# A change to a kernel

A Trainium2 kernel in raw Bass. Each change is traced through the code before it is run; then its result is given, and at the end why.

## The inputs

From the reference program:

~~~python
kernel_name = 'mk_flamingo_gated_d2_seqx_r8_5a30d8'
~~~

The reference program's inputs, by name, type and shape:

~~~text
x: float32 [4, 256, 256]
ctx_2048: float32 [4, 256, 256]
g_xattn: float32 [2]
g_ffn: float32 [2]
L0_xattn_Wq: float32 [256, 256]
L0_xattn_bq: float32 [256]
L0_xattn_Wkv: float32 [256, 512]
L0_xattn_bkv: float32 [512]
L0_xattn_Wp: float32 [256, 256]
L0_xattn_bp: float32 [256]
L0_ffn_router_weight: float32 [32, 256]
L0_ffn_e_bias: float32 [32]
L0_ffn_Wg: float32 [32, 176, 256]
L0_ffn_Wu: float32 [32, 176, 256]
L0_ffn_Wd: float32 [32, 256, 176]
L0_ffn_sWg: float32 [352, 256]
L0_ffn_sWu: float32 [352, 256]
L0_ffn_sWd: float32 [256, 352]
L1_ffn_gate_w: float32 [256, 32]
L1_ffn_wg: float32 [32, 256, 96]
L1_ffn_wu: float32 [32, 256, 96]
L1_ffn_wd: float32 [32, 96, 256]
L1_ffn_sg: float32 [256, 192]
L1_ffn_su: float32 [256, 192]
L1_ffn_sd: float32 [192, 256]
~~~

## The kernel

This version passes the check below. Parts that the changes do not touch are left out, as marked.

~~~python
from contextlib import ExitStack
import concourse.bass as bass
from concourse import mybir
F32 = mybir.dt.float32
F32R = mybir.dt.float32r
F16 = mybir.dt.float16
BF16 = mybir.dt.bfloat16
ALU = mybir.AluOpType
ACT = mybir.ActivationFunctionType
AX = mybir.AxisListType
P = 128
T = 1024
NT = T // P
D = 256
KD = D // P
BANK = 512
NH = T // BANK
HEADS0, HD0 = 16, 16
Q_PARTS = (0, 0, 0, 1, 1, 1, 2, 2)
# ... lines 20 to 25 stand in the diff
SMIN = 1e-8
BATCH, SEQ = 4, 256
HEADS1, HD1 = 8, 32
EXPERTS = 32
ROWS = P // EXPERTS
GROUPS, GTOP = 8, 4
BIG = 3.0e38
EPS = 1e-5
RING = 4
class Chain:
    def __init__(self, engine, done):
        self.engine, self.done, self.count = engine, done, 0
    def __call__(self, instruction):
        self.count += 1
        instruction.then_inc(self.done, 1)
        self.engine.wait_ge(self.done, self.count)
def build(nc, a, dbg=None):
    ctx = ExitStack()
    with ctx:
# ... lines 45 to 51 left out
        def bank16(b, dt):
            return bank(b).bitcast(dt)
# ... lines 54 to 56 left out
        ctxT = sb("ctxT", [P, KD, T])
        actT_hi = sb("actT_hi", [P, KD, T], F32R)
        actT_lo = sb("actT_lo", [P, KD, T], F32R)
        wp_raw = sb("wp_raw", [P, KD, D])
        wp_hi = sb("wp_hi", [P, KD, D], F32R)
        wp_lo = sb("wp_lo", [P, KD, D], F32R)
        rw_raw = sb("rw_raw", [P, 2, KD, EXPERTS])
        rw_hi = sb("rw_hi", [P, 2, KD, EXPERTS], F32R)
        rw_lo = sb("rw_lo", [P, 2, KD, EXPERTS], F32R)
        bp_b = sb("bp_b", [P, D])
        eb_b = sb("eb_b", [P, EXPERTS])
        gates = sb("gates", [P, 4])
        tgate = sb("tgate", [P, 4])
        ident = sb("ident", [P, P])
        ident16 = sb("ident16", [P, P], F16)
        identb = sb("identb", [P, P], BF16)
        sv = sb("sv", [P, KD])
        out_scale = sb("out_scale", [P, KD])
        v16 = sb("v16", [P, NT, D], BF16)
        osb = sb("osb", [P, NT, D])
        stats = sb("stats", [P, NT, 6])
        mv = sb("mv", [P, NT, 2])
        rstd = sb("rstd", [P, NT])
        half = sb("half", [P, NT])
        comb_p = sb("comb_p", [P, T])
# ... lines 82 to 98 stand in the diff
            wkv_hi = sb("wkv_hi", [P, KD, 2 * D], F32R, prep)
            wkv_lo = sb("wkv_lo", [P, KD, 2 * D], F32R, prep)
            bq_b = sb("bq_b", [P, D], F32, prep)
            bk_b = sb("bk_b", [P, D], F32, prep)
            bv_c = sb("bv_c", [P, KD], F32, prep)
            tok = sb("tok", [P, NT, D], F32, prep)
            tok2 = sb("tok2", [P, NT, D], F32, prep)
            q_rows = sb("q_rows", [P, NT * HEADS0, PAIRS, HD0], BF16, prep)
            amax = sb("amax", [P, NT * HEADS0], F32, prep)
            step_of = sb("step_of", [P, NT * HEADS0], F32, prep)
# ... lines 109 to 115 stand in the diff
        nmax = sb("nmax", [P, 2])
        esum = sb("esum", [P, HEADS0, NT])
        rden = sb("rden", [P, 2, NT])
        wraw = sb("wraw", [P, RING, 3 * D])
        whi = sb("whi", [P, RING, 3 * D], F32R)
        wlo = sb("wlo", [P, RING, 3 * D], F32R)
        h_hi = sb("h_hi", [P, 2, T], F32R)
        h_lo = sb("h_lo", [P, 2, T], F32R)
        kspace = kflat.bitcast(F32)
        qspace = qstack[:, :, :].rearrange("p a n -> p (a n)").bitcast(F32)
        taken = {"k": 0, "q": 0}
        def view(which, n):
            space, at = (kspace, taken["k"]) if which == "k" else (qspace, taken["q"])
            taken[which] = at + n
            return space[:, at:at + n]
        s_g = view("k", T)
        u_c = view("k", T)
        h_f = view("k", T)
        yT = view("k", KD * T).rearrange("p (k t) -> p k t", k=KD)
# ... lines 135 to 160 left out
        def norm_stats(dve, step, src, done):
            for t in range(NT):
                step(dve.bn_stats(stats[:, t, :], src[:, t, :])) if t == NT - 1 else \
                    dve.bn_stats(stats[:, t, :], src[:, t, :])
            for t in range(NT):
                last = dve.bn_aggr(mv[:, t, :], stats[:, t, :])
            last.then_inc(done, 1)
        def norm_rstd(pool, step, stats_ready, done):
            pool.wait_ge(stats_ready, 1)
            step(pool.tensor_scalar(rstd[:, :], mv[:, :, 1], 1.0, EPS, ALU.mult, ALU.add))
            pool.tensor_tensor(rstd[:, :], rstd[:, :], half[:, :], ALU.pow).then_inc(done, 1)
        def norm_apply(dve, rstd_ready, done):
            dve.wait_ge(rstd_ready, 1)
            for t in range(NT):
                dve.tensor_scalar(xn[:, t, :], x[:, t, :], mv[:, t, 0:1], rstd[:, t:t + 1],
                                  ALU.subtract, ALU.mult).then_inc(done, 1)
        c1 = {n: sem("c1_" + n) for n in (
            "dve", "pool", "act", "ident", "wkv_hi", "wkv_lo", "wq_hi", "wq_lo", "ctx_hi", "ctx_lo", "stats",
            "rstd", "xn", "k_ps", "k_sb", "v_ps", "v_sb", "x_ps", "x_hi", "x_lo", "q_ps", "q_sb",
            "k_hat", "k_high", "k_rest", "k_mid", "k_low", "k_rows", "q_hat", "q_high", "q_rest", "q_mid", "q_low",
            "q_rows", "st_ps", "st_a", "st_d", "vi", "vt_ps", "v16", "late")}
        STACK_ON_ACT = [i % 5 in (0, 2, 4) for i in range(2 * HEADS0)]
# ... lines 183 to 188 stand in the diff
        def over_dims(v):
            return v.unsqueeze(2).to_broadcast([P, NT * HEADS0, HD0])
        def stack_out(copy, i):
            dst = (kstack, qstack)[i // HEADS0]
            return copy(dst[:, i % HEADS0, :], bank16(6 + i % 2, BF16))
        with nc.Block() as block:
            @block.sync
            def _(sp):
                for k in range(KD):
                    sp.dma_start(ctxT[:, k, :], a["ctxT"][k * P:(k + 1) * P, :]).then_inc(ld["ctxT"], 16)
                sp.dma_start(x[:, :, :], a["x"].rearrange("(n p) d -> p n d", p=P)).then_inc(ld["x"], 16)
                sp.dma_start(wq_raw, a["Wq"].rearrange("(k p) n -> p k n", p=P)).then_inc(ld["wq"], 16)
                sp.dma_start(ctok[:, :, :], a["ctx"].rearrange("(n p) d -> p n d", p=P)).then_inc(ld["ctok"], 16)
                sp.dma_start(wp_raw[:, :, :], a["Wp"].rearrange("(k p) n -> p k n", p=P)).then_inc(ld["wp"], 16)
                sp.dma_start(rw_raw[:, :, :, :], a["rw"].rearrange("l (k p) n -> p l k n", p=P)).then_inc(ld["rw"], 16)
            @block.gpsimd
            def _(pool):
                step = Chain(pool, c1["pool"])
                pool.memset(half[:, :], -0.5)
                step(pool.memset(ident[:, :], 0.0))
                step(pool.affine_select(out=ident[:, :], in_=ident[:, :], compare_op=ALU.not_equal, fill=1.0,
                                        base=0, pattern=[[-1, P]], channel_multiplier=1))
                pool.tensor_copy(ident16[:, :], ident[:, :]).then_inc(c1["ident"], 1)
                pool.tensor_copy(identb[:, :], ident[:, :]).then_inc(c1["ident"], 1)
                pool.wait_ge(c1["wkv_hi"], 1)
                pool.tensor_tensor(wkv_lo[:, :, :], wkv_raw, wkv_hi[:, :, :].bitcast(F32),
                                   ALU.subtract).then_inc(c1["wkv_lo"], 1)
                norm_rstd(pool, step, c1["stats"], c1["rstd"])
# ... lines 217 to 235 stand in the diff
                act.dma_start(bk_b[:, :], a["bk"].partition_broadcast(P)).then_inc(ld["b"], 16)
                act.dma_start(bv_c[:, :], a["bv"]).then_inc(ld["b"], 16)
                act.dma_start(bq_b[:, :], a["bq"].partition_broadcast(P)).then_inc(ld["b"], 16)
                act.dma_start(bp_b[:, :], a["bp"].partition_broadcast(P)).then_inc(ld["b"], 16)
                act.dma_start(eb_b[:, :], a["e_bias"].partition_broadcast(P)).then_inc(ld["b"], 16)
                act.dma_start(gates[:, 0:2], a["g_xattn"].partition_broadcast(P)).then_inc(ld["g"], 16)
                act.dma_start(gates[:, 2:4], a["g_ffn"].partition_broadcast(P)).then_inc(ld["g"], 16)
                act.wait_ge(ld["wkv"], 16)
                act.activation(wkv_hi[:, :, :], wkv_raw, ACT.Copy).then_inc(c1["wkv_hi"], 1)
                act.wait_ge(ld["ctxT"], 32)
                for k in range(KD):
                    act.activation(actT_hi[:, k, :], ctxT[:, k, :], ACT.Copy).then_inc(c1["ctx_hi"], 1)
                act.wait_ge(ld["wq"], 16)
                act.activation(wq_hi[:, :, :], wq_raw, ACT.Copy).then_inc(c1["wq_hi"], 1)
                act.wait_ge(ld["g"], 32)
                act.activation(tgate[:, :], gates[:, :], ACT.Tanh)
                act.wait_ge(ld["b"], 80)
                for c in range(KD):
                    for n in range(NH):
                        u = c * NH + n
                        act.wait_ge(c1["v_ps"], u + 1)
                        act.activation(vT[:, c, n * BANK:(n + 1) * BANK], bank(2 + u % 2), ACT.Identity,
                                       bias=bv_c[:, c:c + 1]).then_inc(c1["v_sb"], 1)
                for k in range(KD):
                    for n in range(NH):
                        u = k * NH + n
                        act.wait_ge(c1["x_ps"], u + 1)
                        act.activation(actT_hi[:, k, n * BANK:(n + 1) * BANK], bank(4 + u % 2),
                                       ACT.Copy).then_inc(c1["x_hi"], 1)
                act.wait_ge(c1["k_hat"], 1)
                act.activation(k_rows[:, :, 0, :], tokh, ACT.Copy).then_inc(c1["k_high"], 1)
                act.wait_ge(ld["wp"], 16)
                act.activation(wp_hi[:, :, :], wp_raw[:, :, :], ACT.Copy).then_inc(c1["late"], 1)
                act.wait_ge(ld["rw"], 16)
# ... lines 270 to 292 stand in the diff
                for k in range(KD):
                    dve.wait_ge(c1["ctx_hi"], k + 1)
                    dve.tensor_tensor(actT_lo[:, k, :], ctxT[:, k, :], actT_hi[:, k, :].bitcast(F32),
                                      ALU.subtract).then_inc(c1["ctx_lo"], 1)
                dve.wait_ge(ld["x"], 16)
                norm_stats(dve, step, x, c1["stats"])
                dve.wait_ge(ld["b"], 80)
                def evacuate(u, ps, sb_, bias_b):
                    dve.wait_ge(ps, u + 1)
                    dve.tensor_tensor(tok[:, 2 * u:2 * u + 2, :],
# ... lines 303 to 309 stand in the diff
                    step(dve.tensor_scalar(step_of[:, :], amax[:, :], 1.0 / QMAX, SMIN, ALU.mult, ALU.max))
                    step(dve.reciprocal(inv[:, :], step_of[:, :]))
                    if scale != 1.0:
                        step(dve.tensor_scalar(inv[:, :], inv[:, :], scale, None, ALU.mult))
                    step(dve.tensor_tensor(tokh2, tokh, over_dims(inv[:, :]), ALU.mult))
                    step(dve.tensor_scalar(tokh2, tokh2, ROUND, ROUND, ALU.add, ALU.subtract))
                    dve.tensor_tensor(tokh, tokh2, over_dims(step_of[:, :]), ALU.mult).then_inc(c1[name + "_hat"], 1)
                def lower_parts(rows, mid, low, name):
                    dve.wait_ge(c1[name + "_high"], 1)
                    dve.tensor_tensor(tokh2, tokh, rows[:, :, 0, :], ALU.subtract).then_inc(c1[name + "_rest"], 1)
                    dve.wait_ge(c1[name + "_mid"], 1)
                    dve.tensor_tensor(rows[:, :, low, :], tokh2, rows[:, :, mid, :],
                                      ALU.subtract).then_inc(c1[name + "_low"], 1)
                for u in range(2):
                    evacuate(u, c1["k_ps"], c1["k_sb"], bk_b)
                norm_apply(dve, c1["rstd"], c1["xn"])
                for u in range(2, NT // 2):
                    evacuate(u, c1["k_ps"], c1["k_sb"], bk_b)
                dve.wait_ge(c1["k_sb"], NT // 2)
                for k in range(KD):
                    for n in range(NH):
                        u = k * NH + n
                        dve.wait_ge(c1["x_hi"], u + 1)
# ... lines 333 to 339 stand in the diff
                step(dve.tensor_scalar(sv[:, :], vmax[:, :], 1.0 / QMAX, SMIN, ALU.mult, ALU.max))
                step(dve.reciprocal(vinv[:, :], sv[:, :]))
                for c in range(KD):
                    step(dve.tensor_scalar(vT[:, c, :], vT[:, c, :], vinv[:, c:c + 1], ROUND, ALU.mult, ALU.add))
                dve.tensor_scalar(out_scale[:, :], sv[:, :], 1.0 / PMAX, None, ALU.mult)
                dve.tensor_scalar(viT, vT, ROUND, None, ALU.subtract).then_inc(c1["vi"], 1)
                for u in range(NT // 2):
                    evacuate(u, c1["q_ps"], c1["q_sb"], bq_b)
                dve.wait_ge(c1["q_sb"], NT // 2)
                def stacks(first, last):
                    for i in range(first, last):
# ... lines 351 to 364 stand in the diff
                    for u in range(NT // 2):
                        if u >= 2:
                            pe.wait_ge(sb_, u - 1)
                        for j in range(2):
                            tt = slice((2 * u + j) * P, (2 * u + j + 1) * P)
                            for k in range(KD):
                                last = mm3(pe, bank(u % 2)[:, j * D:(j + 1) * D], actT_hi[:, k, tt],
                                           actT_lo[:, k, tt], w_hi[:, k, 0:D], w_lo[:, k, 0:D],
                                           start=k == 0, stop=k == KD - 1)
                        last.then_inc(ps, 1)
                pe.wait_ge(c1["wkv_lo"], 1)
                pe.wait_ge(c1["ctx_lo"], KD)
                project_tokens(wkv_hi, wkv_lo, c1["k_ps"], c1["k_sb"])
                for c in range(KD):
                    for n in range(NH):
                        u = c * NH + n
                        if u >= 2:
                            pe.wait_ge(c1["v_sb"], u - 1)
                        cols = slice(D + c * P, D + (c + 1) * P)
                        cut = slice(n * BANK, (n + 1) * BANK)
                        for k in range(KD):
                            last = mm3(pe, bank(2 + u % 2), wkv_hi[:, k, cols], wkv_lo[:, k, cols],
                                       actT_hi[:, k, cut], actT_lo[:, k, cut], start=k == 0, stop=k == KD - 1)
                        last.then_inc(c1["v_ps"], 1)
                pe.wait_ge(c1["ident"], 2)
                pe.wait_ge(c1["xn"], NT)
                for k in range(KD):
                    for n in range(NH):
                        u = k * NH + n
                        if u >= 2:
                            pe.wait_ge(c1["x_lo"], u - 1)
                        for j in range(BANK // P):
                            last = pe.transpose(bank(4 + u % 2)[:, j * P:(j + 1) * P],
                                                xn[:, n * (BANK // P) + j, k * P:(k + 1) * P], ident[:, :])
                        last.then_inc(c1["x_ps"], 1)
# ... lines 400 to 414 stand in the diff
                pe.wait_ge(c1["vi"], 1)
                for c in range(KD):
                    for t in range(NT):
                        last = pe.transpose(bank16(2 + c, BF16)[:, t * P:(t + 1) * P],
                                            viT[:, c, t * P:(t + 1) * P], identb[:, :])
# ... lines 420 to 425 stand in the diff
        if dbg == 1:
# ... lines 427 to 433 stand in the diff
            body(0, True, False)
            with engine.Fori(1, turns - 1) as turn:
                body(turn, False, False)
            body(turns - 1, False, True)
        wt = {layer: [sem(f"w_ld{layer}_{i}") for i in range(RING)] for layer in range(2)}
        TILES = {0: a["wffn0"].shape[0], 1: a["wffn1"].shape[0]}
        with nc.Block() as block:
            @block.sync
            def _(sp):
                for j in range(RING):
                    sp.dma_start(wraw[:, j, :], a["wffn0"][j]).then_inc(wt[0][j], 16)
            @block.tensor
            def _(pe):
                def scores(s, head):
                    s_now, u = s
                    z = 2 * (u % 2)
                    for n in range(NH):
                        last = pe.matmul(bank(z + n),
                                         qstack[:, :, :].rearrange("p a n -> p (a n)")[:, bass.ds(s_now * P, P)],
                                         kflat[:, bass.ds(head * T + n * BANK, BANK)],
                                         start=True, stop=True)
                    last.then_inc(c2["scores"], 1)
                def attend(turn, u):
                    s = turn * TURN + u
                    pe.wait_ge(c2["pT_act"], s + 1)
                    pe.wait_ge(c2["pT_dve"], s + 1)
                    head, qt = turn * 2 + u // NT, u % NT
                    for k in range(NT):
                        last = pe.matmul(bank(6 + (u // NT) % 2)[:, qt * HD0:(qt + 1) * HD0], pT[:, u % 2, k, :],
                                         v16[:, k, bass.ds(head * HD0, HD0)], start=k == 0, stop=k == NT - 1)
                    last.then_inc(c2["out_ps"], 1)
                def body(turn, first, last_turn):
                    for u in range(TURN):
                        s = turn * TURN + u
                        if first and u == 0:
                            for v in range(2):
                                scores((v, v), 0)
                        if not (last_turn and u >= TURN - 2):
                            pe.wait_ge(c2["exp"], s + 1)
                            scores((s + 2, u), turn * 2 + (u + 2) // NT)
                        pe.wait_ge(c2["p16"], s + 1)
# ... lines 475 to 481 stand in the diff
                        if not (first and u == 0):
                            if (u - 1) % NT == 0 and not first:
                                pe.wait_ge(c2["out_sb"], turn * 2 + (u - 1) // NT - 1)
                            attend(turn, u - 1)
                    if last_turn:
                        attend(turn, TURN - 1)
                in_turns(pe, HEADS0 // 2, body)
            @block.scalar
            def _(act):
                def copy_out(turn, u):
                    act.wait_ge(c2["pT_a"], turn * TURN + u + 1)
                    act.activation(pT[:, u % 2, 0:ACT_TILES, :],
                                   bank16(4, F16)[:, 0:ACT_TILES * P].rearrange("p (k q) -> p k q", q=P),
                                   ACT.Copy, bias=-LIFT).then_inc(c2["pT_act"], 1)
                def body(turn, first, last_turn):
                    for u in range(TURN):
# ... lines 498 to 508 left out
                in_turns(act, HEADS0 // 2, body)
            @block.vector
            def _(dve):
                def copy_out(turn, u):
                    dve.wait_ge(c2["pT_d"], turn * TURN + u + 1)
                    dve.tensor_scalar(pT[:, u % 2, ACT_TILES:NT, :],
                                      bank16(5, F16)[:, 0:(NT - ACT_TILES) * P].rearrange("p (k q) -> p k q", q=P),
                                      LIFT, None, ALU.subtract).then_inc(c2["pT_dve"], 1)
# ... lines 517 to 521 left out
                def head_out(turn, n):
# ... lines 523 to 525 left out
                    dve.tensor_tensor(osb[:, :, bass.ds(head * HD0, HD0)],
                                      bank(6 + n % 2)[:, 0:NT * HD0].rearrange("p (t d) -> p t d", t=NT),
                                      rden[:, n % 2, :].unsqueeze(2).to_broadcast([P, NT, HD0]),
                                      ALU.mult).then_inc(c2["out_sb"], 1)
# ... lines 530 to 547 left out
                in_turns(dve, HEADS0 // 2, body)
            @block.gpsimd
            def _(pool):
                def body(turn, first, last_turn):
                    for u in range(TURN):
# ... lines 553 to 557 left out
                        pool.tensor_scalar(p16[:, u % 2, :], e[:, u % 2, :], PMAX, LIFT, ALU.mult,
                                           ALU.add).then_inc(c2["p16"], 1)
                in_turns(pool, HEADS0 // 2, body)
        if dbg == 2:
            return
        def transposed(pe, src, ps, freed):
            for k in range(KD):
                for n in range(NH):
# ... lines 566 to 568 left out
                    for j in range(BANK // P):
                        last = pe.transpose(bank(4 + u % 2)[:, j * P:(j + 1) * P],
                                            src[:, n * (BANK // P) + j, k * P:(k + 1) * P], ident[:, :])
                    last.then_inc(ps, 1)
        def split_hi(act, ps, done, scale=None):
            for k in range(KD):
                for n in range(NH):
                    u = k * NH + n
                    act.wait_ge(ps, u + 1)
                    act.activation(actT_hi[:, k, n * BANK:(n + 1) * BANK], bank(4 + u % 2), ACT.Copy,
                                   scale=scale[:, k:k + 1] if scale is not None else 1.0).then_inc(done, 1)
        def split_lo(dve, hi_done, done, scale=None):
            for k in range(KD):
                for n in range(NH):
                    u = k * NH + n
                    cut = slice(n * BANK, (n + 1) * BANK)
                    dve.wait_ge(hi_done, u + 1)
                    if scale is None:
                        last = dve.tensor_tensor(actT_lo[:, k, cut], bank(4 + u % 2), actT_hi[:, k, cut].bitcast(F32),
                                                 ALU.subtract)
                    else:
                        last = dve.scalar_tensor_tensor(actT_lo[:, k, cut], bank(4 + u % 2), scale[:, k:k + 1],
                                                        actT_hi[:, k, cut].bitcast(F32), ALU.mult, ALU.subtract)
                    last.then_inc(done, 1)
        def router_product(pe, layer, out_bank, done):
            for t in range(NT):
                for k in range(KD):
                    tt = slice(t * P, (t + 1) * P)
                    last = mm3(pe, bank(out_bank)[:, t * EXPERTS:(t + 1) * EXPERTS], actT_hi[:, k, tt], actT_lo[:, k, tt],
                               rw_hi[:, layer, k, :], rw_lo[:, layer, k, :], start=k == 0, stop=k == KD - 1)
            last.then_inc(done, 1)
        def pick(dve, step, values, found, marked):
            for t in range(NT):
                last = dve.max(found[:, t, :], values[:, t, :])
            step(last)
            for t in range(NT):
                last = dve.match_replace(marked[:, t, :], found[:, t, :], values[:, t, :], -BIG)
            step(last)
        def combine(dve, step, scale, done):
            step(dve.tensor_tensor(chosen, chosen, score, ALU.mult))
            step(dve.tensor_reduce(den, chosen, AX.X, ALU.add))
            step(dve.tensor_scalar(den, den, 1e-20, None, ALU.add))
            step(dve.reciprocal(den, den))
            step(dve.tensor_tensor(chosen, chosen, den.unsqueeze(2).to_broadcast([P, NT, EXPERTS]), ALU.mult))
            dve.tensor_scalar(comb4, chosen.unsqueeze(3).to_broadcast([P, NT, EXPERTS, ROWS]), scale, None,
                              ALU.mult).then_inc(done, 1)
        def route0(dve, step, scores_ready, done):
            step(dve.memset(gpad[:, :, GROUPS:GROUPS + 4], BIG))
            dve.wait_ge(scores_ready, 1)
            step(dve.tensor_tensor(sfc, score, eb_b[:, :].unsqueeze(1).to_broadcast([P, NT, EXPERTS]), ALU.add))
# ... lines 619 to 629 left out
            step(dve.tensor_tensor(gpad[:, :, 0:GROUPS], t1, t2, ALU.add))
            pick(dve, step, gpad, top8, gout)
            step(dve.tensor_tensor(gmask, gout[:, :, 0:GROUPS], gpad[:, :, 0:GROUPS], ALU.not_equal))
            step(dve.tensor_tensor(chosen.rearrange("p t (g i) -> p (t g) i", g=GROUPS),
                                   sfc.rearrange("p t (g i) -> p (t g) i", g=GROUPS),
                                   gmask.rearrange("p t g -> p (t g)").unsqueeze(2).to_broadcast([P, NT * GROUPS, 4]),
                                   ALU.mult))
# ... lines 637 to 646 left out
        def combine_transposed(pe, ready, done):
            pe.wait_ge(ready, 1)
            flat = comb4.rearrange("p t e r -> p t (e r)")
            for t in range(NT):
                last = pe.transpose(bank(2 + t // 4)[:, (t % 4) * P:(t % 4 + 1) * P], flat[:, t, :], ident[:, :])
            last.then_inc(done, 1)
        def normalize_and_route(layer, name):
            c = {n: sem(f"{name}_{n}") for n in ("dve", "pool", "stats", "rstd", "xn", "x_ps", "x_hi", "x_lo", "route_ps",
                                                 "score", "comb", "comb_ps")}
            with nc.Block() as block:
# ... lines 657 to 660 left out
                def _(act):
# ... lines 662 to 666 left out
                    act.activation(comb_p[:, :], bank(2, 2), ACT.Copy)
# ... lines 668 to 681 left out
        def experts(layer, name):
# ... lines 683 to 697 left out
            with nc.Block() as block:
                @block.sync
                def _(sp):
                    def load(j, slot):
                        at = j if peeled(j) else sp.snap(j)
                        sp.wait_ge(c["w_lo"], j - RING + 1)
                        sp.dma_start(wraw[:, slot, :], weights[bass.ds(at, 1)].rearrange("a p n -> (a p) n")).then_inc(w_ld[slot], 16)
# ... lines 705 to 710 left out
                def _(pool):
                    def body(j, i, turn, _):
                        pool.wait_ge(c["w_hi"], j + 1)
                        pool.tensor_tensor(wlo[:, i, :], wraw[:, i, :], whi[:, i, :].bitcast(F32),
                                           ALU.subtract).then_inc(c["w_lo"], 1)
                    in_loop(pool, body)
                @block.scalar
                def _(act):
                    def weights_hi(j, i, n):
# ... lines 720 to 722 left out
                        act.activation(whi[:, i, :], wraw[:, i, :], ACT.Copy).then_inc(c["w_hi"], 1)
                    def body(j, i, turn, _):
                        for n in range(NH):
                            cut = slice(n * BANK, (n + 1) * BANK)
# ... lines 727 to 730 left out
                        for n in range(NH):
                            cut = slice(n * BANK, (n + 1) * BANK)
                            act.wait_ge(c["h"], j * NH + n + 1)
                            act.activation(h_hi[:, i % 2, cut], h_f[:, cut], ACT.Copy).then_inc(c["h_hi"], 1)
# ... lines 735 to 741 left out
                def _(dve):
                    def body(j, i, turn, is_routed):
                        for n in range(NH):
                            cut = slice(n * BANK, (n + 1) * BANK)
# ... lines 746 to 748 left out
                            if is_routed:
                                dve.tensor_tensor(u_c[:, cut], bank(6 + n), comb_p[:, cut], ALU.mult).then_inc(c["uc"], 1)
# ... lines 751 to 756 left out
                            dve.tensor_tensor(h_f[:, cut], s_g[:, cut], u_c[:, cut], ALU.mult).then_inc(c["h"], 1)
                        for n in range(NH):
                            cut = slice(n * BANK, (n + 1) * BANK)
                            dve.wait_ge(c["h_hi"], j * NH + n + 1)
                            dve.tensor_tensor(h_lo[:, i % 2, cut], h_f[:, cut], h_hi[:, i % 2, cut].bitcast(F32),
                                              ALU.subtract).then_inc(c["h_lo"], 1)
                    in_loop(dve, body)
                @block.tensor
                def _(pe):
                    def gate_up(j, i):
                        pe.wait_ge(c["w_lo"], j + 1)
                        for n in range(NH):
                            cut = slice(n * BANK, (n + 1) * BANK)
                            for half_, b, read, made in ((0, 4, "silu", "g_ps"), (1, 6, "uc", "u_ps")):
                                if not (peeled(j) and j == 0):
                                    pe.wait_ge(c[read], (j - 1) * NH + n + 1)
                                for k in range(KD):
                                    at = (k * 2 + half_) * P
                                    last = mm3(pe, bank(b + n), whi[:, i, at:at + P], wlo[:, i, at:at + P],
                                               actT_hi[:, k, cut], actT_lo[:, k, cut], start=k == 0, stop=k == KD - 1)
                                last.then_inc(c[made], 1)
                    def down(j, i):
                        first = peeled(j) and j == 0
                        final = peeled(j) and j == tiles - 1
                        for n in range(NH):
                            cut = slice(n * BANK, (n + 1) * BANK)
                            pe.wait_ge(c["h_lo"], j * NH + n + 1)
                            for k in range(KD):
                                at = 2 * D + k * P
                                last = mm3(pe, bank(2 * k + n), whi[:, i, at:at + P], wlo[:, i, at:at + P],
# ... lines 787 to 795 left out
        def expert_sum(name):
            c = {n: sem(f"{name}_{n}") for n in ("y_a", "y_d", "t_ps", "x")}
            def on_act(act):
                act.activation(yT[:, 0, :], bank(0, 2), ACT.Copy).then_inc(c["y_a"], 1)
            def on_dve(dve, gate):
                dve.tensor_copy(yT[:, 1, :], bank(2, 2)).then_inc(c["y_d"], 1)
                for q in range(NT // 2):
                    dve.wait_ge(c["t_ps"], q + 1)
                    dve.scalar_tensor_tensor(x[:, 2 * q:2 * q + 2, :], bank(4 + q).rearrange("p (t n) -> p t n", t=2),
                                             tgate[:, gate:gate + 1], x[:, 2 * q:2 * q + 2, :],
                                             ALU.mult, ALU.add).then_inc(c["x"], 1)
# ... lines 807 to 818 left out
        with nc.Block() as block:
# ... lines 820 to 823 left out
            def _(pe):
                transposed(pe, osb, c3["o_ps"], c3["o_lo"])
                pe.wait_ge(c3["o_lo"], KD * NH)
                for u in range(NT // 2):
                    for j in range(2):
                        tt = slice((2 * u + j) * P, (2 * u + j + 1) * P)
                        for k in range(KD):
                            last = mm3(pe, bank(u)[:, j * D:(j + 1) * D], actT_hi[:, k, tt], actT_lo[:, k, tt],
                                       wp_hi[:, k, :], wp_lo[:, k, :], start=k == 0, stop=k == KD - 1)
                    last.then_inc(c3["y_ps"], 1)
            @block.vector
            def _(dve):
                split_lo(dve, c3["o_hi"], c3["o_lo"], out_scale)
                for u in range(NT // 2):
                    two = slice(2 * u, 2 * u + 2)
                    dve.wait_ge(c3["y_ps"], u + 1)
                    dve.tensor_tensor(xn[:, two, :], bank(u).rearrange("p (t n) -> p t n", t=2),
                                      bp_b[:, :].unsqueeze(1).to_broadcast([P, 2, D]), ALU.add).then_inc(c3["y"], 1)
                    dve.wait_ge(c3["y"], u + 1)
                    dve.scalar_tensor_tensor(x[:, two, :], xn[:, two, :], tgate[:, 0:1], x[:, two, :], ALU.mult, ALU.add)
# ... lines 844 to 857 left out
        with nc.Block() as block:
# ... lines 859 to 876 left out
            def _(act):
                sum_act(act)
                def copy_out(turn, u):
                    act.wait_ge(c6["pT_ps"], turn * TURN1 + u + 1)
                    act.activation(a1pT[:, u % 2, :, :], bank(2 + u % 2).rearrange("p (k m) -> p k m", k=2),
                                   ACT.Copy).then_inc(c6["pT"], 1)
                def body(turn, first, last_turn):
                    for u in range(TURN1):
# ... lines 885 to 888 left out
                        for m in range(2):
                            last = act.activation(a1p[:, u % 2, m, :], bank(u % 2)[:, m * D:(m + 1) * D], ACT.Exp,
                                                  bias=a1nb[:, u % 2, m:m + 1], scale=SCALE1,
# ... lines 892 to 899 left out
            def _(dve):
# ... lines 901 to 905 left out
                def normalize(turn, u):
# ... lines 907 to 910 left out
                    for m in range(2):
                        last = dve.tensor_scalar(a1p[:, u % 2, m, :], a1p[:, u % 2, m, :], a1rs[:, u % 2, m:m + 1], None,
                                                 ALU.mult)
                    last.then_inc(c6["p"], 1)
                def tile_out(turn, n):
# ... lines 916 to 918 left out
                    dve.scalar_tensor_tensor(xt, bank(4 + n % 2)[:, 0:D], tgate[:, 1:2], xt, ALU.mult,
                                             ALU.add).then_inc(c6["x"], 1)
                def body(turn, first, last_turn):
                    for u in range(TURN1):
# ... lines 923 to 927 left out
                        dve.tensor_scalar(a1nb[:, u % 2, :], a1mx[:, u % 2, :], -SCALE1, None, ALU.mult).then_inc(c6["bias"], 1)
# ... lines 929 to 937 left out
            def _(pe):
                sum_pe(pe)
                def scores(turn, u):
# ... lines 941 to 943 left out
                    rows = slice(j * HD1, (j + 1) * HD1)
                    for m in range(2):
                        last = pe.matmul(bank(u % 2)[:, m * D:(m + 1) * D], a1q[rows, slot, m * P:(m + 1) * P],
                                         a1k[rows, slot, :], start=True, stop=True)
                    last.then_inc(c6["scores"], 1)
                def attend(turn, u):
                    slot, j = u // PER_TILE % 2, u % PER_TILE
                    pe.wait_ge(c6["pT"], turn * TURN1 + u + 1)
                    cols = slice(j * HD1, (j + 1) * HD1)
# ... lines 953 to 1009 left out
def _expert_tiles(gate, up, down, s_gate, s_up, s_down):
# ... lines 1011 to 1015 left out
    rows = down.reshape(e_, j, ROWS, d).transpose(1, 0, 2, 3).reshape(j * P, d)
# ... lines 1017 to 1019 left out
    r = np.concatenate([rows, s_down, np.zeros((pad, d), gate.dtype)], 0)
# ... lines 1021 to 1024 left out
def _arrays(inp):
    import numpy as np
    i = {k: np.asarray(v) for k, v in inp.items()}
    x = i["x"].reshape(T, D)
    c = i["ctx_2048"].reshape(T, D)
    return {
        "x": np.ascontiguousarray(x), "ctx": np.ascontiguousarray(c), "ctxT": np.ascontiguousarray(c.T),
        "g_xattn": i["g_xattn"], "g_ffn": i["g_ffn"],
        "Wq": i["L0_xattn_Wq"], "bq": i["L0_xattn_bq"], "Wkv": i["L0_xattn_Wkv"], "bk": i["L0_xattn_bkv"][:D],
        "bv": np.ascontiguousarray(i["L0_xattn_bkv"][D:].reshape(KD, P).T),
        "Wp": i["L0_xattn_Wp"], "bp": i["L0_xattn_bp"], "e_bias": i["L0_ffn_e_bias"],
        "rw": np.ascontiguousarray(np.stack([i["L0_ffn_router_weight"].T, i["L1_ffn_gate_w"]])),
        "wffn0": _expert_tiles(i["L0_ffn_Wg"].transpose(0, 2, 1), i["L0_ffn_Wu"].transpose(0, 2, 1),
                               i["L0_ffn_Wd"].transpose(0, 2, 1), i["L0_ffn_sWg"].T, i["L0_ffn_sWu"].T,
                               i["L0_ffn_sWd"].T),
# ... lines 1040 to 1042 left out
def kernel(**inputs):
# ... lines 1044 to 1050 left out
    dram["out"] = nc.dram_tensor("out", (T, D), F32, kind="ExternalOutput").ap()
# ... lines 1052 to 1054 left out
~~~

## The check

Each version is built for the chip and then run in the instruction-level simulator with its race detector on. The run must end, and the outputs must be finite and agree with the reference within bounds. A version can fail by a data race, a semaphore race, a deadlock, NaN or inf, wrong values, a read of memory that it has not written, or a refusal by the build. The simulator fills memory that was never written with NaN and refuses most reads of bytes that still belong to an earlier tile. The race detector takes semaphore waits and drains, with what follows from them, as order. Queue order serves between TensorE's matmuls and transposes, except in the row-tile case below; on another engine it does not order a compute instruction's write after an earlier compute instruction's read, whatever the distance. It also counts as data races, when nothing orders them, two engines on one PSUM bank and 32-partition quadrant, reads included; two matmuls from different row tiles of one tiling mode into one bank and quadrant; and two Pool instructions in which different Q7 cores both read or both write the same 16 partitions, the cores being counted from each operand's start partition. A wait on an engine's compute instruction covers its earlier compute instructions. Most reads of SBUF or PSUM bytes last written under another tensor's name are refused, padding included.

## Change 1, to the kernel above

~~~diff
--- before.py
+++ after.py
@@ -20,6 +20,7 @@
 K_PARTS = (0, 1, 2, 0, 1, 2, 0, 1)
 PAIRS = len(Q_PARTS)
 assert PAIRS * HD0 == P
+K_SLOTS = 5
 ROUND = 1.5 * 2.0 ** 23
 LIFT = 1024.0
 QMAX, PMAX = 127.0, 255.0
@@ -82,17 +83,18 @@
         qstack = sb("qstack", [P, HEADS0, T], BF16)
         kstack = sb("kstack", [P, HEADS0, T], BF16)
         kflat = kstack[:, :, :].rearrange("p a n -> p (a n)")
-        KEEP = 7
-        at = [KEEP * T]
-        def in_kstack(n, dt):
+        qflat = qstack[:, :, :].rearrange("p a n -> p (a n)")
+        at = {"k": 0, "q": 0}
+        def in_stack(which, n, dt):
             size = n * (2 if dt == F32 else 1)
-            at[0] += size
-            return kflat[:, at[0] - size:at[0]].bitcast(dt)
-        wkv_raw = in_kstack(KD * 2 * D, F32).rearrange("p (k n) -> p k n", k=KD)
-        wq_raw = in_kstack(KD * D, F32).rearrange("p (k n) -> p k n", k=KD)
-        vT = in_kstack(KD * T, F32).rearrange("p (k t) -> p k t", k=KD)
-        viT = in_kstack(KD * T, BF16).rearrange("p (k t) -> p k t", k=KD)
-        assert at[0] <= HEADS0 * T
+            at[which] += size
+            return (kflat if which == "k" else qflat)[:, at[which] - size:at[which]].bitcast(dt)
+        wkv_raw = in_stack("k", KD * 2 * D, F32).rearrange("p (k n) -> p k n", k=KD)
+        wq_raw = in_stack("k", KD * D, F32).rearrange("p (k n) -> p k n", k=KD)
+        vT = in_stack("q", KD * T, F32).rearrange("p (k t) -> p k t", k=KD)
+        viT = in_stack("q", KD * T, BF16).rearrange("p (k t) -> p k t", k=KD)
+        k_rows = in_stack("q", NT * HEADS0 * K_SLOTS * HD0, BF16).rearrange("p (x r d) -> p x r d", r=K_SLOTS, d=HD0)
+        assert max(at.values()) <= HEADS0 * T
         with ExitStack() as prep:
             wq_hi = sb("wq_hi", [P, KD, D], F32R, prep)
             wq_lo = sb("wq_lo", [P, KD, D], F32R, prep)
@@ -109,7 +111,6 @@
             inv = sb("inv", [P, NT * HEADS0], F32, prep)
             vmax = sb("vmax", [P, KD], F32, prep)
             vinv = sb("vinv", [P, KD], F32, prep)
-        k_rows = qstack[:, :, :].rearrange("p a n -> p (a n)").rearrange("p (x r d) -> p x r d", r=PAIRS, d=HD0)
         e = sb("e", [P, 2, T])
         p16 = sb("p16", [P, 2, T], F16)
         pT = sb("pT", [P, 2, NT, P], BF16)
@@ -183,6 +184,7 @@
         def stack_copied(i):
             mine = STACK_ON_ACT[i]
             return c1["st_a" if mine else "st_d"], sum(1 for v in STACK_ON_ACT[:i + 1] if v == mine)
+        Q_AFTER = 8
         by_head = "p t (h d) -> p (t h) d"
         tokh = tok[:, :, :].rearrange(by_head, h=HEADS0)
         tokh2 = tok2[:, :, :].rearrange(by_head, h=HEADS0)
@@ -217,19 +219,17 @@
                 pool.wait_ge(c1["wq_hi"], 1)
                 pool.tensor_tensor(wq_lo[:, :, :], wq_raw, wq_hi[:, :, :].bitcast(F32),
                                    ALU.subtract).then_inc(c1["wq_lo"], 1)
-                pool.wait_ge(c1["k_high"], 1)
-                pool.wait_ge(c1["k_mid"], 1)
-                pool.tensor_copy(k_rows[:, :, 3:5, :], k_rows[:, :, 0:2, :])
-                pool.tensor_copy(k_rows[:, :, 6:8, :], k_rows[:, :, 0:2, :]).then_inc(c1["k_rows"], 1)
-                pool.wait_ge(c1["late"], 2)
-                pool.tensor_tensor(wp_lo[:, :, :], wp_raw[:, :, :], wp_hi[:, :, :].bitcast(F32), ALU.subtract)
-                pool.tensor_tensor(rw_lo[:, :, :, :], rw_raw[:, :, :, :], rw_hi[:, :, :, :].bitcast(F32), ALU.subtract)
-                pool.wait_ge(c1["q_high"], 1)
-                pool.tensor_copy(q_rows[:, :, 1:3, :], q_rows[:, :, 0, :].unsqueeze(2).to_broadcast(
-                    [P, NT * HEADS0, 2, HD0])).then_inc(c1["q_rows"], 1)
-                pool.wait_ge(c1["q_mid"], 1)
-                pool.tensor_copy(q_rows[:, :, 4:6, :], q_rows[:, :, 3, :].unsqueeze(2).to_broadcast(
-                    [P, NT * HEADS0, 2, HD0])).then_inc(c1["q_rows"], 1)
+                for rows, waits, src, dst in ((k_rows, "k_high", 0, (3,)), (k_rows, "k_mid", 1, (4,)),
+                                              (q_rows, "q_high", 0, (1, 2)), (q_rows, "q_mid", 3, (4, 5))):
+                    if waits == "q_high":
+                        pool.wait_ge(c1["late"], 2)
+                        pool.tensor_tensor(wp_lo[:, :, :], wp_raw[:, :, :], wp_hi[:, :, :].bitcast(F32), ALU.subtract)
+                        pool.tensor_tensor(rw_lo[:, :, :, :], rw_raw[:, :, :, :], rw_hi[:, :, :, :].bitcast(F32),
+                                           ALU.subtract)
+                    pool.wait_ge(c1[waits], 1)
+                    for d in dst:
+                        last = pool.tensor_scalar(rows[:, :, d, :], rows[:, :, src, :], 1.0, None, ALU.mult)
+                    last.then_inc(c1["k_rows" if rows is k_rows else "q_rows"], 1)
             @block.scalar
             def _(act):
                 act.dma_start(wkv_raw, a["Wkv"].rearrange("(k p) n -> p k n", p=P)).then_inc(ld["wkv"], 16)
@@ -270,23 +270,17 @@
                 act.activation(rw_hi[:, :, :, :], rw_raw[:, :, :, :], ACT.Copy).then_inc(c1["late"], 1)
                 act.wait_ge(c1["k_rest"], 1)
                 act.activation(k_rows[:, :, 1, :], tokh2, ACT.Copy).then_inc(c1["k_mid"], 1)
-                act.wait_ge(c1["k_low"], 1)
-                act.activation(k_rows[:, :, 5, :], k_rows[:, :, 2, :], ACT.Copy).then_inc(c1["k_rows"], 1)
                 def stacks(first, last):
                     for i in range(first, last):
                         if STACK_ON_ACT[i]:
                             act.wait_ge(c1["st_ps"], i + 1)
                             stack_out(lambda o, p_: act.activation(o, p_, ACT.Copy), i).then_inc(c1["st_a"], 1)
-                stacks(0, KEEP)
+                stacks(0, Q_AFTER)
                 act.wait_ge(c1["q_hat"], 1)
                 act.activation(q_rows[:, :, 0, :], tokh, ACT.Copy).then_inc(c1["q_high"], 1)
                 act.wait_ge(c1["q_rest"], 1)
                 act.activation(q_rows[:, :, 3, :], tokh2, ACT.Copy).then_inc(c1["q_mid"], 1)
-                act.wait_ge(c1["v16"], KD)
-                stacks(KEEP, HEADS0)
-                act.wait_ge(c1["q_low"], 1)
-                act.activation(q_rows[:, :, 7, :], q_rows[:, :, 6, :], ACT.Copy).then_inc(c1["q_rows"], 1)
-                stacks(HEADS0, 2 * HEADS0)
+                stacks(Q_AFTER, 2 * HEADS0)
             @block.vector
             def _(dve):
                 step = Chain(dve, c1["dve"])
@@ -303,7 +297,7 @@
                                       bank(u % 2).rearrange("p (t n) -> p t n", t=2),
                                       bias_b[:, :].unsqueeze(1).to_broadcast([P, 2, D]),
                                       ALU.add).then_inc(sb_, 1)
-                def quantize(scale, parts, name):
+                def quantize(scale, name):
                     step(dve.tensor_reduce(amax[:, :], tokh, AX.X, ALU.max, apply_absolute_value=True))
                     if scale != 1.0:
                         step(dve.tensor_scalar(amax[:, :], amax[:, :], scale, None, ALU.mult))
@@ -333,7 +327,7 @@
                         cut = slice(n * BANK, (n + 1) * BANK)
                         dve.tensor_tensor(actT_lo[:, k, cut], bank(4 + u % 2), actT_hi[:, k, cut].bitcast(F32),
                                           ALU.subtract).then_inc(c1["x_lo"], 1)
-                quantize(1.0, None, "k")
+                quantize(1.0, "k")
                 lower_parts(k_rows, 1, 2, "k")
                 dve.wait_ge(c1["v_sb"], KD * NH)
                 step(dve.tensor_reduce(vmax[:, :], vT, AX.X, ALU.max, apply_absolute_value=True))
@@ -351,14 +345,15 @@
                         if not STACK_ON_ACT[i]:
                             dve.wait_ge(c1["st_ps"], i + 1)
                             stack_out(dve.tensor_copy, i).then_inc(c1["st_d"], 1)
-                quantize(HD0 ** -0.5, None, "q")
-                stacks(0, KEEP)
+                quantize(HD0 ** -0.5, "q")
                 lower_parts(q_rows, 3, 6, "q")
+                dve.wait_ge(c1["q_low"], 1)
+                dve.tensor_copy(q_rows[:, :, 7, :], q_rows[:, :, 6, :]).then_inc(c1["q_rows"], 1)
                 for c in range(KD):
                     dve.wait_ge(c1["vt_ps"], c + 1)
                     dve.tensor_copy(v16[:, :, c * P:(c + 1) * P],
                                     bank16(2 + c, BF16).rearrange("p (t n) -> p t n", t=NT)).then_inc(c1["v16"], 1)
-                stacks(KEEP, 2 * HEADS0)
+                stacks(0, 2 * HEADS0)
             @block.tensor
             def _(pe):
                 def project_tokens(w_hi, w_lo, ps, sb_):
@@ -400,15 +395,23 @@
                 def stack(i):
                     if i >= 2:
                         pe.wait_ge(*stack_copied(i - 2))
-                    rows = (k_rows, q_rows[:, :, :, :])[i // HEADS0].rearrange("p (t h) r d -> p t h (r d)", h=HEADS0)
+                    is_q, h = divmod(i, HEADS0)
+                    flat = (k_rows, q_rows[:, :, :, :])[is_q].rearrange("p (t h) r d -> p t h (r d)", h=HEADS0)
+                    into = bank16(6 + i % 2, BF16)
                     for t in range(NT):
-                        last = pe.transpose(bank16(6 + i % 2, BF16)[:, t * P:(t + 1) * P],
-                                            rows[:, t, i % HEADS0, :], identb[:, :])
+                        at_ = slice(t * P, (t + 1) * P)
+                        if is_q:
+                            last = pe.transpose(into[:, at_], flat[:, t, h, :], identb[:, :])
+                        else:
+                            for side in range(2):
+                                last = pe.transpose(into[side * P // 2:(side + 1) * P // 2, at_],
+                                                    flat[:, t, h, side * HD0:side * HD0 + P // 2], identb[:, :])
                     last.then_inc(c1["st_ps"], 1)
                 pe.wait_ge(c1["x_lo"], KD * NH)
                 pe.wait_ge(c1["wq_lo"], 1)
                 pe.wait_ge(c1["k_sb"], NT // 2)
                 project_tokens(wq_hi, wq_lo, c1["q_ps"], c1["q_sb"])
+                pe.wait_ge(c1["k_low"], 1)
                 pe.wait_ge(c1["k_rows"], 2)
                 for i in range(2):
                     stack(i)
@@ -420,6 +423,7 @@
                     last.then_inc(c1["vt_ps"], 1)
                 for i in range(2, HEADS0):
                     stack(i)
+                pe.wait_ge(c1["v16"], KD)
                 pe.wait_ge(c1["q_rows"], 3)
                 for i in range(HEADS0, 2 * HEADS0):
                     stack(i)
@@ -427,7 +431,7 @@
             return
         TURN = 2 * NT
         ACT_TILES = 3
-        PARTS = (range(ACT_TILES), range(ACT_TILES, NT))
+        TILES_OF = (range(ACT_TILES), range(ACT_TILES, NT))
         c2 = {n: sem("c2_" + n) for n in (
             "pool_go", "max", "rden", "scores", "exp", "p16", "pT_a", "pT_d", "pT_act", "pT_dve", "out_ps", "out_sb", "wraw")}
         def in_turns(engine, turns, body):
@@ -475,7 +479,7 @@
                         for part, made, read in ((0, "pT_a", "pT_act"), (1, "pT_d", "pT_dve")):
                             if not (first and u == 0):
                                 pe.wait_ge(c2[read], s)
-                            for n, k in enumerate(PARTS[part]):
+                            for n, k in enumerate(TILES_OF[part]):
                                 done = pe.transpose(bank16(4 + part, F16)[:, n * P:(n + 1) * P],
                                                     p16[:, u % 2, k * P:(k + 1) * P], ident16[:, :])
                             done.then_inc(c2[made], 1)
~~~

### Trace

1. Hunks in order.
 - Adds `K_SLOTS = 5`.
 - `in_stack` replaces `in_kstack`: `wkv_raw`, `wq_raw` stay in `kstack`; `vT`, `viT` and a 5-slot `k_rows` go to `qstack`.
 - The old 8-slot `k_rows` view goes.
 - Adds `Q_AFTER = 8`.
 - Pool: K copies fill slots 3 and 4 by `tensor_scalar`; the q copies are put in the same loop (`k_rows`, `q_rows`, `late`).
 - ACT: loses the slot-5 and q slot-7 copies and the `v16` wait; `stacks(0, Q_AFTER)` now stands ahead of `q_high`.
 - DVE: `quantize` loses an argument; `stacks(0, KEEP)` goes; gains the q slot-7 copy; all its stack copies now come last.
 - PE: K stacks become two 64-row transposes per tile; adds waits on `k_low` and `v16`.
 - `PARTS` becomes `TILES_OF`.

2. Space in the stacks. In `k`: `wkv_raw` takes 1024*2 = 2048 elements and `wq_raw` 512*2 = 1024, total 3072. In `q`: `vT` takes 2048*2 = 4096, `viT` 2048, and `k_rows` 8*16*5*16 = 10240, total 16384. The limit `HEADS0 * T` is 16384, so the assert holds with nothing to spare and the three views are disjoint.

3. Does the five-slot K layout hold the right parts? Slots 0, 1, 2 are high, mid and low; Pool writes 3 from 0 and 4 from 1. Side 0 takes columns 0:64, slots 0,1,2,3 = parts 0,1,2,0. Side 1 takes columns 16:80, slots 1,2,3,4 = parts 1,2,0,1. Together that is `K_PARTS = (0, 1, 2, 0, 1, 2, 0, 1)`. The values agree.

4. Are the half transposes legal? The input is [128, 64] bf16, the identity [128, 128], the output 64 partitions starting at 0 or 64 by 128 columns in bank 6 or 7. The Trainium skill's tensor engine page derives the column tile from the output's start partition, allowed at 0/32/64/96. Both sides contract all 128 rows, so they differ in column tile only, not in row tile. Each run of 128 bf16 elements is even and aligned on 4 bytes, as the PSUM rule for two-byte transposes wants. This closes.

5. Who writes `k_rows` before PE reads it? Slot 0: ACT, `k_high`; slot 1: ACT, `k_mid`; slot 2: DVE, `k_low`; slots 3 and 4: Pool, each incrementing `k_rows`, the total being 2. PE now does `pe.wait_ge(c1["k_low"], 1)` and `pe.wait_ge(c1["k_rows"], 2)`. Pool waited on `k_high` and `k_mid`, so slots 0 and 1 are covered through it. For q, Pool increments `q_rows` twice (after slots 1,2 and after 4,5) and DVE once (slot 7), total 3, matching `wait_ge(c1["q_rows"], 3)`. The DVE copy follows its own wait on `q_low`.

6. Can a copy into `qstack` or `kstack` overwrite live views? `qstack` is written only for i >= 16, after `st_ps` >= 17, and PE by then has finished all K transposes and the viT transposes. `kstack` 0..2 covers the raw weights; PE has waited `wkv_lo` and `wq_lo` before `stack(0)`, and those follow the hi reads. Both close.

7. With DVE's early `stacks(0, KEEP)` gone, does the ring of two banks still turn? `STACK_ON_ACT[i]` is true for i % 5 in (0, 2, 4). ACT owns 0, 2, 4, 5, 7, ...; DVE owns 1, 3, 6, 8, .... `stack(i)` on PE begins with `pe.wait_ge(*stack_copied(i - 2))` for i >= 2.
 - PE: `project_tokens` for q finishes as DVE evacuates it. `stack(0)` and `stack(1)` raise `st_ps` to 2. `vi` is set by DVE before the q evacuation, so the viT transposes go through.
 - PE `stack(2)`: `stack_copied(0)` is (`st_a`, 1). ACT copies 0 after `st_ps` >= 1, so this passes; `st_ps` = 3.
 - ACT copies 2 after `st_ps` >= 3; `st_a` = 2.
 - PE `stack(3)`: `stack_copied(1)` is (`st_d`, 1). It needs DVE's copy of stack 1.
 - ACT's next in `stacks(0, Q_AFTER)` is i = 4: `act.wait_ge(c1["st_ps"], 5)`, while `st_ps` is 3.

8. Where is DVE then? Its order is now `quantize(HD0 ** -0.5, "q")`, `lower_parts(q_rows, 3, 6, "q")`, the slot-7 copy, the `v16` copies, and only then `stacks(0, 2 * HEADS0)`. `lower_parts` opens with `dve.wait_ge(c1[name + "_high"], 1)`, that is `q_high` >= 1. The only increment of `q_high` printed is ACT's `act.activation(q_rows[:, :, 0, :], tokh, ACT.Copy).then_inc(c1["q_high"], 1)`, which stands after `stacks(0, Q_AFTER)`.

9. Does any other engine break the circle? Pool is at `pool.wait_ge(c1["q_high"], 1)` and increments neither `st_d` nor `st_ps`. The sync engine only loads. `st_d` is raised only in DVE's `stacks`, and `st_ps` only in PE's `stack`. The circle is complete: ACT at `st_ps` >= 5 needs PE's `stack(4)`, behind `stack(3)`; `stack(3)` at `st_d` >= 1 needs DVE's copy 1; DVE at `q_high` >= 1 needs ACT past i = 4. In the earlier text DVE ran `stacks(0, KEEP)`, supplying copies 1, 3 and 6 before it asked for `q_high`; that removed line was what fed the ring. An ACT prefix that stopped before i = 4 would be free of this circle, but `Q_AFTER` is 8.

10. Remaining places. The Pool `tensor_scalar` copies are bf16 in SBUF with operands on the same partitions, so each core stays with its own partitions. ACT no longer waits on `v16`; PE takes that wait before the Q stacks instead. The rename `TILES_OF` reaches its one printed user. None fails ahead of the circle on the printed lines.

11. Weighing: layout, space and ordering checks hold, and no race or refusal appears before the stacks. The wait circle of steps 7 to 9 depends on no timing and is met on every schedule in the first block. The forecast is a run that never ends, with ACT, PE, DVE and Pool all waiting.

Verdict before the run: it deadlocks (chance of passing: 3 in 100).

### Result

The version deadlocked.

~~~text
DeadlockException: Deadlock detected!
simulate(): machine quiescent with 68 timeline(s) still parked — deadlock:
  core 0 I-140: parked on SemWait { wait: SyncWait { sync_type: semaphore, id: 143, ant_name: Some("c1_st_ps"), wait_mode: sem_ge_imm, wait_value: Some(5), wait_reg: None }, receive_overhead_ns: 8 }
  core 0 I-281: parked on SemWait { wait: SyncWait { sync_type: semaphore, id: 138, ant_name: Some("c1_q_high"), wait_mode: sem_ge_imm, wait_value: Some(1), wait_reg: None }, receive_overhead_ns: 7 }
[cut]
~~~

## Trying a fix

Steps 7 to 9 found this circle. I-140 waiting on `c1_st_ps` at 5 is ACT's copy 4, and I-281 waiting on `c1_q_high` at 1 matches DVE or Pool. `Q_AFTER = 8` puts that copy ahead of `q_high`; the prefix must stop before 4.

~~~diff
--- before.py
+++ after.py
@@ -185,5 +185,5 @@
             mine = STACK_ON_ACT[i]
             return c1["st_a" if mine else "st_d"], sum(1 for v in STACK_ON_ACT[:i + 1] if v == mine)
-        Q_AFTER = 8
+        Q_AFTER = 4
         by_head = "p t (h d) -> p (t h) d"
         tokh = tok[:, :, :].rearrange(by_head, h=HEADS0)
~~~

ACT's prefix now holds copies 0 and 2, which need only `st_ps` 1 and 3. PE reaches 3 without DVE, so `q_high` and `q_mid` follow, and DVE gets to `v16` and copy 1. The copies' sets and counts stay the same, as do the space totals. The remaining risk is a second fault behind the hang, in the half transposes or the reused `qstack`; the recount of their waits shows none. Chance of passing: 88 in 100.

The patched version passed the check.

The run confirms that the patched version ends and passes; it was not run on a chip. The patch cures the fault and gives up ACT's copies 4, 5 and 7 ahead of `q_high`. "must stop before 4" holds only while DVE's copies stay last: `stacks(0, Q_AFTER)` on DVE before its `lower_parts` for q would also break the circle. "without DVE" is true of stack copies only, since PE still waits for DVE's `vi`.

## Why change 1 failed

The rule comes from the code: in-order queues must not form a cycle of semaphore waits. Before the change, DVE's `stacks(0, KEEP)` stood ahead of its q `lower_parts`, so the two-bank ring kept turning while ACT finished its prefix. The Trainium skill's page on debugging hangs lists unsatisfiable waits as a cause of hangs, so a chip would hang too; not run.

The trace in hindsight. The forecast was right. Steps 7 to 9 decided it, and they hold.

The message settles that the run stops. The five-slot K layout and the 64-row transposes of steps 3 and 4 also stand in the patched version, so the simulator accepts them; what a chip does with them is not run.

To carry over. When copies that drain a two-bank ring are divided between two engines and one engine's copies move behind a wait, follow the ring to the first copy owned by that engine, and check that the engine which must satisfy that wait does not first need, directly or through other engines, a step of the ring that stands behind that copy.
